# A change to a kernel

A Trainium2 kernel in Tile for eight cores. Each change is traced through the code before it is run; then its result is given, and at the end why.

## The inputs

From the reference program:

~~~python
kernel_name = 'mk_seq_preln_d1_jaxref_r8_27410b'
~~~

The reference program's inputs, by name, type and shape, before any split over the cores:

~~~text
L0_attn_hidden_states: bfloat16 [4, 512, 256]
L0_attn_norm1_w: bfloat16 [256]
L0_attn_in_proj_w: bfloat16 [256, 1288]
L0_attn_conv_w: bfloat16 [768, 4]
L0_attn_conv_b: bfloat16 [768]
L0_attn_dt_bias: bfloat16 [8]
L0_attn_A_log: bfloat16 [8]
L0_attn_D_param: bfloat16 [8]
L0_attn_mixer_norm_w: bfloat16 [512]
L0_attn_out_proj_w: bfloat16 [512, 256]
L0_attn_norm2_w: bfloat16 [256]
L0_attn_gate_w: bfloat16 [256, 704]
L0_attn_up_w: bfloat16 [256, 704]
L0_attn_down_w: bfloat16 [704, 256]
L0_ffn_gate_w: bfloat16 [256, 8]
L0_ffn_w1: bfloat16 [8, 256, 896]
L0_ffn_w2: bfloat16 [8, 896, 256]
L0_ffn_w3: bfloat16 [8, 256, 896]
~~~

## The kernel

This version passes the check below. Lines that stand in the diff are not repeated here, as marked.

~~~python
import concourse.bass as bass
import concourse.tile as tile
from concourse import mybir
from concourse.replica_groups import get_cc_xor_peer_info
F32 = mybir.dt.float32
BF = mybir.dt.bfloat16
I32 = mybir.dt.int32
ALU = mybir.AluOpType
ACT = mybir.ActivationFunctionType
AX = mybir.AxisListType
ENG = mybir.EngineType
NE = 8
CAP = 96
N_ARMS = 256
def input_shard_spec():
    return {"L0_attn_hidden_states": (("core_a", "core_b"), None, None)}
def kernel(tc, ins, outs):
# ... lines 18 to 24 stand in the diff
        tc.sbuf_pool(name="r", bufs=3) as rp,
        tc.psum_pool(name="ps", bufs=7) as pp,
        tc.psum_pool(name="pacc", bufs=1) as pa,
    ):
        def W(shape, dt, name):
            return wp.tile(shape, dt, name=name)
        def A(shape, dt, name, tag=None):
            return ap_.tile(shape, dt, name=name, tag=tag or name)
        def PS(shape=(128, 512), dt=F32):
            return pp.tile(list(shape), dt, name="ps", tag="ps")
        def rsqrt(dst, src, eps, name):
            n = dst.shape[1]
            x = A([128, n], F32, name + "_x")
            y = A([128, n], I32, name + "_y")
            t = A([128, n], F32, name + "_t")
            yf = y[:].bitcast(F32)
            def half(o):
                return [lambda: nc.vector.tensor_tensor(t[:], yf, yf, ALU.mult),
                        lambda: nc.vector.scalar_tensor_tensor(t[:], t[:], -0.5, x[:], ALU.mult, ALU.mult),
                        lambda: nc.vector.scalar_tensor_tensor(o, t[:], 1.5, yf, ALU.add, ALU.mult)]
            return [lambda: nc.vector.tensor_scalar(x[:], src, float(eps), None, ALU.add),
                    lambda: nc.vector.tensor_scalar(y[:], x[:].bitcast(I32), -0.5, float(0x5F3759DF), ALU.mult, ALU.add),
                    *half(yf), *half(dst)]
# ... lines 48 to 53 stand in the diff
        inw_src = g["in_proj_w"].rearrange("(k p) n -> p k n", p=128)
        Q.dma_start(out=inw[:, :, 512:1288], in_=inw_src[:, :, 512:1288])
        convw = W([128, 6, 4], BF, "convw")
# ... lines 57 to 62 stand in the diff
            eng.dma_start(out=t[:], in_=src[:].unsqueeze(0).to_broadcast((128, n)))
            return t
        def mask(name, dt, op, cm, step, base, n=128):
            t = W([128, n], dt, name)
            P.memset(t[:], 1.0)
            P.affine_select(out=t[:], in_=t[:], compare_op=op, fill=0.0, base=base,
                            pattern=[[step, n]], channel_multiplier=cm)
            return t
# ... lines 71 to 124 stand in the diff
        Q.dma_start(out=wg[:, :, 0:704], in_=g["gate_w"].rearrange("(k p) n -> p k n", p=128))
        Q.dma_start(out=wu[:, :, 0:704], in_=g["up_w"].rearrange("(k p) n -> p k n", p=128))
        Q.dma_start(out=wd[:, 0:5, :], in_=g["down_w"][0:640].rearrange("(k p) n -> p k n", p=128))
        Q.dma_start(out=wd[0:64, 5, :], in_=g["down_w"][640:704])
        fgw = W([128, 2, 8], BF, "fgw")
        Q.dma_start(out=fgw[:], in_=g["f_gate_w"].rearrange("(k p) n -> p k n", p=128))
        w1, w3, w2 = [], [], []
        for e in range(NE):
            w1.append(W([128, 2, 896], BF, f"w1_{e}"))
            w3.append(W([128, 2, 896], BF, f"w3_{e}"))
            w2.append(W([128, 7, 256], BF, f"w2_{e}"))
        def load_expert(e):
            Q.dma_start(out=w1[e][:], in_=g["f_w1"][e].rearrange("(k p) n -> p k n", p=128))
            Q.dma_start(out=w3[e][:], in_=g["f_w3"][e].rearrange("(k p) n -> p k n", p=128))
            Q.dma_start(out=w2[e][:], in_=g["f_w2"][e].rearrange("(k p) n -> p k n", p=128))
        load_expert(0)
        s_send = A([128, 512], BF, "s_send")
        s_recv = A([128, 512], BF, "s_recv")
# ... lines 143 to 149 stand in the diff
        acc = pa.tile([128, 2, 256], F32, name="acc")
        def warm(n, cols=256):
            for _ in range(n):
                T.matmul(acc[:].rearrange("p a b -> p (a b)")[:, 0:cols], zero[:, 0:128], zero[:, 0:cols], start=True, stop=True)
        def own(c):
            return xb[:, bass.ds(hb * 2 + c, 1), :].rearrange("p a d -> p (a d)")
        with (
            tc.collective(replica_groups=[list(range(8))], shared_outs=[s_recv[:], gath[:]], sems=2) as cc,
        ):
            st = A([128, 3, 6], F32, "st")
            mv = A([128, 3, 2], F32, "mv")
            for c in range(2):
                V.bn_stats(st[:, c, :], own(c))
            for c in range(2):
                V.bn_aggr(mv[:, c, :], st[:, c, :])
            V.bn_stats(st[:, 2, :], xb[:, 1, :])
            V.bn_aggr(mv[:, 2, :], st[:, 2, :])
            sc = A([128, 3], F32, "sc")
            r1 = A([128, 2], F32, "r1")
# ... lines 169 to 187 stand in the diff
            for i, c in ((1, 0), (2, 1), (0, 2)):
                for k in range(2):
                    T.transpose(hTp[:, k, 128 * i:128 * i + 128], h[:, c, 128 * k:128 * k + 128], ident[:])
            hT = A([128, 2, 260], BF, "hT")
# ... lines 192 to 197 stand in the diff
                for k in range(2):
                    T.matmul(dtp[:, c, :], hT[:, k, 4 + 128 * c:132 + 128 * c], inw[:, k, 1280:1288],
                             start=(k == 0), stop=(k == 1))
            def bcc(t, n=2):
                return t[:].unsqueeze(1).to_broadcast((128, n, 8))
            v = A([128, 2, 8], F32, "v")
            ex = A([128, 2, 8], F32, "ex")
            wv = A([128, 2, 8], F32, "wv")
            ln = A([128, 2, 8], F32, "ln")
            tt = A([128, 2, 8], F32, "tt")
            dt = A([128, 2, 8], F32, "dt")
            dA = A([128, 2, 8], F32, "dA")
            dAb = A([128, 2, 8], BF, "dAb")
            xbc = A([128, 6, 260], BF, "xbc", "b3b")
            def proj(t, eng):
                p = PS([128, 260])
                for k in range(2):
                    T.matmul(p[:], inw[:, k, 512 + 128 * t:640 + 128 * t], hT[:, k, :], start=(k == 0), stop=(k == 1))
                (V.tensor_copy if eng is V else S.copy)(xbc[:, t, :], p[:])
            V.tensor_tensor(v[:], dtp[:], bcc(dtb), ALU.add)
            mkdiag(1)
# ... lines 219 to 261 stand in the diff
                        T.matmul(p[:, 128 * t:128 * t + 128], xbc[:, t, 128 * c + 1 + j:128 * c + 129 + j],
# ... lines 263 to 274 stand in the diff
            V.tensor_tensor(dte[:, 1, :], dte[:, 0, :], e23[:, 1, 1, :], ALU.mult)
            def hbc(s):
# ... lines 277 to 293 stand in the diff
            gm = A([128, 2, 128], BF, "gm")
            V.tensor_tensor(gm[:], gp[:], tri_le[:].unsqueeze(1).to_broadcast((128, 2, 128)), ALU.mult)
            for arm in tc.SwitchCoreId([ENG.Pool], n=N_ARMS):
                peer = get_cc_xor_peer_info(arm.logical, 1, node_id_4=arm.node_id_4)
                cc.remote_dma(s_recv[:], s_send[:], remote_sem=cc.sems[0], pid=peer.peer_pid,
                              routing_id=peer.peer_routing_id, dma_engine_mask=peer.peer_dma_mask)
                cc.wait_inc(cc.sems[0], peer.peer_dma_mask.bit_count(), acquire=[s_recv[:]])
            P.tensor_tensor(xdec[:, 0], xs[:, 0], hbc(dte[:, 0, :]), ALU.mult)
            dummy = A([128, 16], BF, "dummy")
            Q.dma_start(out=dummy[:], in_=s_recv[:, 0:16])
            for e in range(1, NE):
                load_expert(e)
            sz = A([128, 4, 256], BF, "sz")
            for tp in range(2):
                p = PS([128, 2, 256])
                for i in range(2):
                    t = 2 * tp + i
                    for k in range(2):
                        T.matmul(p[:, i, :], inw[:, k, 128 * t:128 * t + 128], hT[:, k, 4:260],
# ... lines 313 to 318 stand in the diff
                c, lo = q // 2, 4 * (q % 2)
                p = PS([128, 4, 128])
                T.matmul(p[:], lhs[:], ta[:, c, :, lo:lo + 4].rearrange("p t h -> p h t"), start=True, stop=True)
# ... lines 322 to 370 stand in the diff
            h1 = A([128, 2, 256], F32, "h1")
            rr = A([128, 2], F32, "rr")
            ss2 = A([128, 2], F32, "ss2")
            rs1 = A([128, 2], F32, "rs1")
            junk = A([128, 2, 256], BF, "junk")
# ... lines 376 to 386 stand in the diff
                for t in range(4):
                    T.matmul(ops[c][:], gT[:, t, cs(c)], wout[:, t, :], start=(t == 0), stop=(t == 3))
            for c in range(2):
                for t in range(4):
                    T.matmul(ssp[:, c:c + 1], sq[:, t, cs(c)], ones[:, 0:1], start=(t == 0), stop=(t == 3))
            warm(3)
            S.activation(rr[:], ssp[:], ACT.Ln, bias=epsn[:, 0:1])
            S.activation(rr[:], rr[:], ACT.Exp, scale=-0.5)
            for c in range(2):
                V.scalar_tensor_tensor(h1[:, c, :], ops[c][:], rr[:, c:c + 1], res[:, c, :], ALU.mult, ALU.add)
                S.activation(junk[:, c, :], h1[:, c, :], ACT.Square, accum_out=ss2[:, c:c + 1])
            S.activation(rs1[:], ss2[:], ACT.Ln, bias=epsn[:, 1:2])
            S.activation(rs1[:], rs1[:], ACT.Exp, scale=-0.5)
            warm(10)
            S.preload_act_table_set("silu_and_others")
            gwf = W([128, 2, 8], F32, "gwf")
            gms = W([128, 8], F32, "gms")
            V.tensor_copy(gwf[:], fgw[:])
            h2p = PS([128, 2, 256], BF)
            for c in range(2):
                V.tensor_scalar(h2[:, c, :], h1[:, c, :], rs1[:, c:c + 1], None, ALU.mult)
                P.tensor_tensor(xhr[:, c, :], h1[:, c, :], xown[:, c, :], ALU.add)
                for k in range(2):
                    T.transpose(h2p[:, k, cs(c)], h2[:, c, 128 * k:128 * k + 128], ident[:])
            h2T = A([128, 2, 256], BF, "h2T")
            V.tensor_scalar(h2T[:, 0, :], h2p[:, 0, :], n2w32[:, 0:1], None, ALU.mult)
            V.tensor_scalar(h2T[:, 1, :], h2p[:, 1, :], n2w32[:, 1:2], None, ALU.mult)
            gmp = PS([128, 8])
            for k in range(2):
                T.matmul(gmp[:], ones32[:], gwf[:, k, :], start=(k == 0), stop=(k == 1))
            V.tensor_scalar(gms[:], gmp[:], 1.0 / 256, None, ALU.mult)
            V.tensor_tensor(gwf[:], gwf[:], gms[:].unsqueeze(1).to_broadcast((128, 2, 8)), ALU.subtract)
            aT = A([128, 6, 256], BF, "aT", "b3c")
            for q in range(3):
                pg = PS([128, 2, 256])
                pu = PS([128, 2, 256])
                for p, w in ((pg, wg), (pu, wu)):
                    for i in range(2):
                        t = 2 * q + i
                        for k in range(2):
                            T.matmul(p[:, i, :], w[:, k, 128 * t:128 * t + 128], h2T[:, k, :], start=(k == 0), stop=(k == 1))
                sg = rp.tile([128, 2, 256], BF, name="sg")
                S.activation(sg[:], pg[:], ACT.Silu)
                V.tensor_tensor(aT[:, 2 * q:2 * q + 2, :], pu[:], sg[:], ALU.mult)
            x2 = A([128, 2, 256], F32, "x2")
            x2p = PS([128, 2, 256])
            x2T = A([128, 2, 256], F32, "x2T")
            for c in range(2):
                p = PS([128, 256])
                for t in range(6):
                    T.matmul(p[:], aT[:, t, cs(c)], wd[:, t, :], start=(t == 0), stop=(t == 5))
                V.tensor_tensor(x2[:, c, :], p[:], xhr[:, c, :], ALU.add)
            st2 = A([128, 2, 6], F32, "st2")
            mv2 = A([128, 2, 2], F32, "mv2")
# ... lines 441 to 451 stand in the diff
                    T.matmul(lgp[:, c, :], x2T[:, k, cs(c)], gwf[:, k, :], start=(k == 0), stop=(k == 1))
            for c in range(2):
                V.bn_aggr(mv2[:, c, :], st2[:, c, :])
            newton = rsqrt(rs2[:], mv2[:, :, 1], 1e-5, "rs2")
            for _ in range(4):
                newton.pop(0)()
            m8 = A([128, 2, 8], F32, "m8")
            msk = A([128, 2, 8], BF, "msk")
            for c in range(2):
                V.max(m8[:, c, :], lgp[:, c, :])
            newton.pop(0)()
            for c in range(2):
                V.tensor_scalar(msk[:, c, :], lgp[:, c, :], m8[:, c, 1:2], None, ALU.is_ge)
            newton.pop(0)()
            newton.pop(0)()
            newton.pop(0)()
            posp = PS([128, 3, 8])
            warm(3)
            T.matmul(posp[:, 0, :], tri_le[:], msk[:, 0, :], start=True, stop=True)
            T.matmul(posp[:, 1, :], tri_le[:], msk[:, 1, :], start=True, stop=False)
            T.matmul(posp[:, 1, :], ones[:], msk[:, 0, :], start=False, stop=True)
            T.matmul(posp[:, 2, :], ones[:], msk[:, 0, :], start=True, stop=False)
            T.matmul(posp[:, 2, :], ones[:], msk[:, 1, :], start=False, stop=True)
            pos = A([128, 2, 8], F32, "pos")
            V.tensor_tensor(pos[:], posp[:, 0:2, :], msk[:], ALU.mult)
            nmr = A([128, 1], F32, "nmr")
            V.scalar_tensor_tensor(nmr[:], mv2[:, 1, 0:1], -1.0, rs2[:, 1:2], ALU.mult, ALU.mult)
            S.activation(xn2[:, 1, :], x2[:, 1, :], ACT.Identity, scale=rs2[:, 1:2], bias=nmr[:])
            V.tensor_scalar(xn2[:, 0, :], x2[:, 0, :], mv2[:, 0, 0:1], rs2[:, 0:1], ALU.subtract, ALU.mult)
            warm(4)
            G = A([128, 2, NE, CAP], BF, "G", "b3a")
            xg = A([128, 2, NE, CAP], BF, "xg", "b3b")
            GT = A([128, NE, 2, 128], BF, "GT", "b4b")
            gs = A([128, NE], F32, "gs")
            def onehot(e):
                for c in range(2):
                    V.tensor_scalar(G[:, c, e, :], iota1[:], pos[:, c, e:e + 1], None, ALU.is_equal)
            def gather(e):
                p = PS([128, 2, CAP])
                for k in range(2):
                    for c in range(2):
                        T.matmul(p[:, k, :], xn2[:, c, 128 * k:128 * k + 128], G[:, c, e, :], start=(c == 0), stop=(c == 1))
                S.copy(xg[:, :, e, :], p[:])
            def flip(e):
                p = PS([128, 2, 128], BF)
                for c in range(2):
                    T.transpose(p[0:CAP, c, :], G[:, c, e, :], ident[:])
                S.copy(GT[0:CAP, e], p[0:CAP])
            he = [None] * NE
            ys = [None] * NE
            def up(e):
                he[e] = rp.tile([128, 7, CAP], BF, name="he")
                for lo, hi in ((0, 4), (4, 7)):
                    n = hi - lo
                    p1 = PS([128, n, CAP])
                    p3 = PS([128, n, CAP])
                    for p, w in ((p1, w1[e]), (p3, w3[e])):
                        for t in range(lo, hi):
                            for k in range(2):
                                T.matmul(p[:, t - lo, :], w[:, k, 128 * t:128 * t + 128], xg[:, k, e, :],
                                         start=(k == 0), stop=(k == 1))
                    s1 = rp.tile([128, 4, CAP], BF, name="s1")
                    S.activation(s1[:, 0:n, :], p1[:], ACT.Silu)
                    V.tensor_tensor(he[e][:, lo:hi, :], p3[:], s1[:, 0:n, :], ALU.mult)
            def down(e):
                p = PS([128, 256])
                for t in range(7):
                    T.matmul(p[0:CAP, :], he[e][:, t, :], w2[e][:, t, :], start=(t == 0), stop=(t == 6))
                ys[e] = rp.tile([128, 256], BF, name="y")
                V.tensor_scalar(ys[e][0:CAP, :], p[0:CAP, :], gs[0:CAP, e:e + 1], None, ALU.mult)
            def combine(e):
                for c in range(2):
                    T.matmul(acc[:, c, :], GT[0:CAP, e, c, :], ys[e][0:CAP, :],
                             start=(e == 0 and c == 0), stop=(e == NE - 1), skip_group_check=True)
            msum = A([128, 2], F32, "msum")
            gate = A([128, 2, 8], F32, "gate")
            gateb = A([128, 2, 8], BF, "gateb")
            hr = A([128, 2], F32, "hr")
            mx = A([128, 1], F32, "mx")
            mxi = A([128, 1], I32, "mxi")
            onehot(0)
            gather(0)
            onehot(1)
            gather(1)
            onehot(2)
            V.tensor_tensor(msum[:], m8[:, :, 0], m8[:, :, 1], ALU.add)
            V.tensor_scalar(hr[:], rs2[:], 0.5, None, ALU.mult)
            for c in range(2):
                V.tensor_scalar(gate[:, c, :], lgp[:, c, :], 2.0, msum[:, c:c + 1], ALU.mult, ALU.subtract)
            up(0)
            gather(2)
            flip(0)
            V.reduce_max(mx[:], posp[:, 2, :], AX.X)
# ... lines 545 to 568 stand in the diff
            for c in range(2):
                V.tensor_tensor(osb[:, c, :], acc[:, c, :], x2[:, c, :], ALU.add)
            for arm in tc.SwitchCoreId([ENG.Pool], n=N_ARMS):
                rank = arm.logical % 8
                base = arm.logical - rank
                if rank:
                    peer = get_cc_xor_peer_info(arm.logical, rank, node_id_4=arm.node_id_4)
                    cc.remote_dma(gath[:, rank, :], osb[:].rearrange("p a b -> p (a b)"), remote_sem=cc.sems[1],
                                  pid=peer.peer_pid, routing_id=peer.peer_routing_id, dma_engine_mask=peer.peer_dma_mask)
                else:
                    total = sum(get_cc_xor_peer_info(base + r, r, node_id_4=arm.node_id_4).peer_dma_mask.bit_count()
                                for r in range(1, 8))
                    P.tensor_copy(gath[:, 0, :], osb[:].rearrange("p a b -> p (a b)"))
                    cc.wait_inc(cc.sems[1], total, acquire=[gath[:]])
        of = out[:, :, :].flatten_outer_dims().rearrange("(r c p) d -> p r c d", c=2, p=128)
        gv = gath[:].rearrange("p r (c d) -> p r c d", c=2)
        Q.dma_start(out=of[:, 0:4], in_=gv[:, 0:4])
        S.dma_start(out=of[:, 4:8], in_=gv[:, 4:8])
        ctx_m.__exit__(None, None, None)
~~~

## The check

Each version is built for the chip and then run in the instruction-level simulator with its race detector on. The run must end, and the outputs must be finite and agree with the reference within bounds. A version can fail by a data race, a semaphore race, a deadlock, NaN or inf, wrong values, a read of memory that it has not written, or a refusal by the build. The simulator fills memory that was never written with NaN and refuses most reads of bytes that still belong to an earlier tile. Tile gives a tile its slot at its first write; tiles of one tag take their slots in the order in which the code first writes them, while other ready work may be reordered; a deadlock over slots is found when the kernel is built. The race detector takes semaphore waits and drains, with what follows from them, as order. Queue order serves between TensorE's matmuls and transposes, except in the row-tile case below; on another engine it does not order a compute instruction's write after an earlier compute instruction's read, whatever the distance. It also counts as data races, when nothing orders them, two engines on one PSUM bank and 32-partition quadrant, reads included; two matmuls from different row tiles of one tiling mode into one bank and quadrant; and two Pool instructions in which different Q7 cores both read or both write the same 16 partitions, the cores being counted from each operand's start partition. A wait on an engine's compute instruction covers its earlier compute instructions. Most reads of SBUF or PSUM bytes last written under another tensor's name are refused, padding included.

## Change 1, to the kernel above

~~~diff
--- before.py
+++ after.py
@@ -18,7 +18,6 @@
     nc = tc.nc
     out = outs[0]
     g = {k.replace("L0_attn_", "").replace("L0_ffn_", "f_"): v for k, v in ins.items()}
-    hb = nc.vector.snap(nc.vector.partition_id() % 2)
     with (
         tc.sbuf_pool(name="w", bufs=1) as wp,
         tc.sbuf_pool(name="a", bufs=1) as ap_,
@@ -48,6 +47,7 @@
         V, S, T, P, Q = nc.vector, nc.scalar, nc.tensor, nc.gpsimd, nc.sync
         ctx_m = tc.manual_schedule(engines={ENG.PE, ENG.Activation, ENG.DVE, ENG.Pool, ENG.SP})
         ctx_m.__enter__()
+        hb = V.snap(V.partition_id() % 2)
         xb = W([128, 4, 256], BF, "xb")
         Q.dma_start(out=xb[:], in_=g["hidden_states"][0].rearrange("(j p) d -> p j d", p=128))
         inw = W([128, 2, 1288], BF, "inw")
@@ -57,6 +57,8 @@
         S.dma_start(out=convw[:], in_=g["conv_w"].rearrange("(t p) j -> p t j", p=128))
         n1w = W([128, 2], BF, "n1w")
         S.dma_start(out=n1w[:], in_=g["norm1_w"].rearrange("(k p) -> p k", p=128))
+        mnw = W([128, 4], BF, "mnw")
+        n2w = W([128, 2], BF, "n2w")
         S.preload_act_table_set("natural_log_exp_and_others")
         def bc_row(eng, name, src, n):
             t = W([128, n], BF, name)
@@ -71,54 +73,44 @@
         zero = W([128, 512], BF, "zero")
         V.memset(zero[:], 0.0)
         eps_sc = W([128, 2], F32, "eps")
-        P.memset(eps_sc[:, 0:1], 1e-11 / (1.0 + 1e-6))
-        P.memset(eps_sc[:, 1:2], 1e-5)
         epsn = W([128, 2], F32, "epsn")
-        P.memset(epsn[:, 0:1], 512e-6)
-        P.memset(epsn[:, 1:2], 256e-6)
-        flag = W([128, 2], F32, "flag")
-        P.memset(flag[:, 0:1], 0.0)
-        P.memset(flag[:, 1:2], 1.0)
+        flag = W([128, 2, 2], F32, "flag")
         ident = mask("ident", BF, ALU.is_equal, 1, -1, 0)
+        for t, i, val in ((eps_sc, 0, 1e-11 / (1.0 + 1e-6)), (eps_sc, 1, 1e-5), (epsn, 0, 512e-6), (epsn, 1, 256e-6)):
+            P.memset(t[:, i:i + 1], val)
+        for i in range(2):
+            for j in range(2):
+                P.memset(flag[:, i, j:j + 1], float(i == j))
         tri_le = mask("tri_le", BF, ALU.is_ge, -1, 1, 0)
         dtb = bc_row(P, "dtb", g["dt_bias"], 8)
         alog = bc_row(P, "alog", g["A_log"], 8)
         trix = W([128, 128, 8], BF, "trix")
+        sflag = A([128, 2], F32, "sflag")
+        V.tensor_copy(sflag[:], flag[:, bass.ds(1 - hb, 1), :].rearrange("p a b -> p (a b)"))
         V.tensor_copy(trix[:], tri_le[:].unsqueeze(2).to_broadcast((128, 128, 8)))
-        convw32 = W([128, 6, 4], F32, "convw32")
-        V.tensor_copy(convw32[:], convw[:])
-        diag = W([128, 6, 4, 128], BF, "diag")
-        def mkd(eng, t, j):
-            eng.tensor_scalar(diag[:, t, j, :], ident[:], convw32[:, t, j:j + 1], None, ALU.mult)
-        for t in (0, 1):
-            for j in range(4):
-                mkd(P, t, j)
-        cbT = W([128, 2], BF, "cbT")
-        P.dma_start(out=cbT[:], in_=g["conv_b"][512:768].rearrange("(k p) -> p k", p=128))
         tri_gt32 = mask("tri_gt32", F32, ALU.is_gt, 1, -1, 0)
         ones32 = W([128, 128], F32, "ones32")
         P.memset(ones32[:], 1.0)
+        row0 = mask("row0", BF, ALU.is_equal, 1, 0, 0)
+        cbrow = W([128, 512], BF, "cbrow")
+        P.memset(cbrow[:].bitcast(F32), 0.0)
+        P.dma_start(out=cbrow[0:1, :], in_=g["conv_b"][0:512].unsqueeze(0))
+        convw32 = W([128, 6, 4], F32, "convw32")
+        diag = W([128, 6, 4, 128], BF, "diag")
+        def mkd(eng, t, j):
+            if eng is S:
+                S.mul(diag[:, t, j, :], ident[:], convw32[:, t, j:j + 1])
+            else:
+                eng.tensor_scalar(diag[:, t, j, :], ident[:], convw32[:, t, j:j + 1], None, ALU.mult)
+        cbT = W([128, 2], BF, "cbT")
+        P.dma_start(out=cbT[:], in_=g["conv_b"][512:768].rearrange("(k p) -> p k", p=128))
+        dbc = bc_row(P, "dbc", g["D_param"], 8)
         tri_gt = mask("tri_gt", BF, ALU.is_gt, 1, -1, 0)
         ones = W([128, 128], BF, "ones")
         P.memset(ones[:], 1.0)
-        row0 = mask("row0", BF, ALU.is_equal, 1, 0, 0)
-        cbrow = W([128, 512], BF, "cbrow")
-        V.memset(cbrow[:], 0.0)
-        P.dma_start(out=cbrow[0:1, :], in_=g["conv_b"][0:512].unsqueeze(0))
-        dbc = bc_row(P, "dbc", g["D_param"], 8)
-        mnw = W([128, 4], BF, "mnw")
-        P.dma_start(out=mnw[:], in_=g["mixer_norm_w"].rearrange("(k p) -> p k", p=128))
-        n2w = W([128, 2], BF, "n2w")
-        P.dma_start(out=n2w[:], in_=g["norm2_w"].rearrange("(k p) -> p k", p=128))
         wg = W([128, 2, 768], BF, "wg")
         wu = W([128, 2, 768], BF, "wu")
         wd = W([128, 6, 256], BF, "wd")
-        P.memset(wg[:, :, 704:768], 0.0)
-        P.memset(wu[:, :, 704:768], 0.0)
-        P.memset(wd[64:128, 5, :], 0.0)
-        ident32 = mask("ident32", F32, ALU.is_equal, 1, -1, 0)
-        iota1 = W([128, CAP], BF, "iota1")
-        P.iota(iota1[:], pattern=[[1, CAP]], base=1, channel_multiplier=0, allow_small_or_imprecise_dtypes=True)
         Q.dma_start(out=inw[:, :, 0:512], in_=inw_src[:, :, 0:512])
         wout0 = W([128, 4, 256], BF, "wout0")
         Q.dma_start(out=wout0[:], in_=g["out_proj_w"].rearrange("(k p) n -> p k n", p=128))
@@ -143,7 +135,7 @@
         osb = A([128, 2, 256], BF, "osb")
         gath = A([128, 8, 512], BF, "gath")
         P.memset(gath[:].rearrange("p a b -> p (a b)").bitcast(F32), 0.0)
-        diags = [(t, j) for t in (4, 5, 2, 3) for j in range(4)]
+        diags = [(t, j) for t in (0, 4, 2, 3) for j in range(4)]
         def mkdiag(n):
             for _ in range(min(n, len(diags))):
                 mkd(V, *diags.pop(0))
@@ -169,19 +161,26 @@
             var = mv[:, :, 1]
             S.activation(sc[:], var, ACT.Ln, bias=eps_sc[:, 0:1])
             S.activation(sc[:], sc[:], ACT.Exp, scale=-0.5)
-            S.activation(r1[:], mv[:, 0:2, 1], ACT.Ln, bias=eps_sc[:, 1:2])
-            S.activation(r1[:], r1[:], ACT.Exp, scale=-0.5)
             negA = A([128, 8], F32, "negA")
             S.activation(negA[:], alog[:], ACT.Exp)
             n1w32 = W([128, 2], F32, "n1w32")
             V.tensor_scalar(n1w32[:], n1w[:], (1.0 + 1e-6) ** -0.5, None, ALU.mult)
-            sflag = A([128, 1], F32, "sflag")
-            V.tensor_copy(sflag[:], flag[:, bass.ds(1 - hb, 1)])
+            V.tensor_copy(convw32[:], convw[:])
+            for j in range(4):
+                mkd(P, 1, j)
+            P.dma_start(out=mnw[:], in_=g["mixer_norm_w"].rearrange("(k p) -> p k", p=128))
+            P.dma_start(out=n2w[:], in_=g["norm2_w"].rearrange("(k p) -> p k", p=128))
+            P.memset(wg[:, :, 704:768], 0.0)
+            P.memset(wu[:, :, 704:768], 0.0)
+            P.memset(wd[64:128, 5, :], 0.0)
+            ident32 = mask("ident32", F32, ALU.is_equal, 1, -1, 0)
+            iota1 = W([128, CAP], BF, "iota1")
+            P.iota(iota1[:], pattern=[[1, CAP]], base=1, channel_multiplier=0, allow_small_or_imprecise_dtypes=True)
             mkdiag(2)
             h = A([128, 3, 256], BF, "h")
             for c in range(2):
                 V.tensor_scalar(h[:, c, :], own(c), mv[:, c, 0:1], sc[:, c:c + 1], ALU.subtract, ALU.mult)
-            V.tensor_scalar(sc[:, 2:3], sc[:, 2:3], flag[:, bass.ds(hb, 1)], None, ALU.mult)
+            V.tensor_tensor(sc[:, 2:3], sc[:, 2:3], sflag[:, 0:1], ALU.mult)
             V.tensor_scalar(h[:, 2, :], xb[:, 1, :], mv[:, 2, 0:1], sc[:, 2:3], ALU.subtract, ALU.mult)
             hTp = PS([128, 2, 384], BF)
             warm(12, 512)
@@ -192,6 +191,9 @@
             mkdiag(4)
             V.tensor_scalar(hT[:, 0, :], hTp[:, 0, 124:384], n1w32[:, 0:1], None, ALU.mult)
             S.mul(hT[:, 1, :], hTp[:, 1, 124:384], n1w32[:, 1:2])
+            for j in range(4):
+                mkd(S, 5, j)
+            S.activation(r1[:], mv[:, 0:2, 1], ACT.Ln, bias=eps_sc[:, 1:2])
             warm(3)
             dtp = PS([128, 2, 8])
             for c in range(2):
@@ -219,43 +221,45 @@
             V.scalar_tensor_tensor(tt[:], v[:], -1.0, v[:], ALU.mult, ALU.min)
             S.activation(ex[:], tt[:], ACT.Exp)
             mkdiag(2)
-            proj(4, V)
+            proj(0, V)
             V.tensor_scalar(wv[:], ex[:], 1.0, None, ALU.add)
             S.activation(ln[:], wv[:], ACT.Ln)
             mkdiag(1)
             V.scalar_tensor_tensor(tt[:], wv[:], 1.0, ex[:], ALU.subtract, ALU.subtract)
             mkdiag(1)
             V.scalar_tensor_tensor(tt[:], v[:], 0.0, tt[:], ALU.max, ALU.subtract)
-            proj(5, S)
+            proj(1, S)
             mkdiag(1)
             V.tensor_tensor(dt[:], ln[:], tt[:], ALU.add)
             mkdiag(1)
             V.scalar_tensor_tensor(dA[:], dt[:], -1.0, bcc(negA), ALU.mult, ALU.mult)
             V.tensor_copy(dAb[:], dA[:])
-            proj(0, V)
+            proj(4, V)
             e23p = PS([128, 2, 16])
             T.matmul(e23p[:, 0, :], tri_gt32[:], dA[:].rearrange("p a b -> p (a b)"), start=True, stop=True)
             T.matmul(e23p[:, 1, :], ones32[:], dA[:].rearrange("p a b -> p (a b)"), start=True, stop=True)
             e23 = A([128, 2, 2, 8], F32, "e23")
             S.activation(e23[:].rearrange("p a b c -> p a (b c)"), e23p[:], ACT.Exp)
-            proj(1, S)
-            mkdiag(2)
-            proj(2, V)
-            proj(3, S)
+            S.activation(r1[:], r1[:], ACT.Exp, scale=-0.5)
+            proj(2, S)
+            proj(3, V)
+            proj(5, S)
             S.preload_act_table_set("silu_and_others")
             mkdiag(24)
+            ta = A([128, 2, 128, 8], BF, "ta", "b4a")
+            V.tensor_tensor(ta[:, 0], trix[:], dAb[:, 0, :].unsqueeze(1).to_broadcast((128, 128, 8)), ALU.mult)
+            DI = W([128, 8, 128], BF, "DI")
+            dbc32 = W([128, 8], F32, "dbc32")
+            V.tensor_copy(dbc32[:], dbc[:])
+            for hh in range(8):
+                V.tensor_scalar(DI[:, hh, :], ident[:], dbc32[:, hh:hh + 1], None, ALU.mult)
             warm(2)
             cb32 = W([128, 2], F32, "cb32")
             V.tensor_copy(cb32[:], cbT[:])
             bT = A([128, 256], BF, "bT")
             cT = A([128, 256], BF, "cT")
-            for t, dst in ((4, bT), (5, cT)):
-                p = PS([128, 256])
-                for j in range(4):
-                    T.matmul(p[:], diag[:, t, j, :], xbc[:, t, 1 + j:257 + j], start=(j == 0), stop=(j == 3))
-                S.activation(dst[:], p[:], ACT.Silu, bias=cb32[:, t - 4:t - 3])
             xs = A([128, 2, 8, 64], BF, "xs")
-            for c in range(2):
+            def conv_x(c):
                 p = PS([128, 512])
                 for t in range(4):
                     for j in range(4):
@@ -263,12 +267,19 @@
                                  diag[:, t, j, :], start=(t == 0 and j == 0), stop=False, skip_group_check=True)
                 T.matmul(p[:], row0[:], cbrow[:], start=False, stop=True, skip_group_check=True)
                 S.activation(xs[:, c].rearrange("p a b -> p (a b)"), p[:], ACT.Silu)
-                if c == 0:
-                    btok = A([128, 2, 128], BF, "btok")
-                    bp = PS([128, 2, 128], BF)
-                    for c2 in range(2):
-                        T.transpose(bp[:, c2, :], bT[:, 128 * c2:128 * c2 + 128], ident[:])
-                    V.tensor_copy(btok[:], bp[:])
+            def conv_bc(t, dst):
+                p = PS([128, 256])
+                for j in range(4):
+                    T.matmul(p[:], diag[:, t, j, :], xbc[:, t, 1 + j:257 + j], start=(j == 0), stop=(j == 3))
+                S.activation(dst[:], p[:], ACT.Silu, bias=cb32[:, t - 4:t - 3])
+            conv_x(0)
+            conv_bc(4, bT)
+            conv_x(1)
+            btok = A([128, 2, 128], BF, "btok")
+            bp = PS([128, 2, 128], BF)
+            for c in range(2):
+                T.transpose(bp[:, c, :], bT[:, 128 * c:128 * c + 128], ident[:])
+            conv_bc(5, cT)
             dte = A([128, 3, 8], F32, "dte")
             V.tensor_tensor(dte[:, 0, :], dt[:, 0, :], e23[:, 0, 0, :], ALU.mult)
             V.tensor_tensor(dte[:, 2, :], dt[:, 1, :], e23[:, 0, 1, :], ALU.mult)
@@ -277,17 +288,16 @@
                 return s.unsqueeze(2).to_broadcast((128, 8, 64))
             xdec = A([128, 3, 8, 64], BF, "xdec", "b3a")
             xdt = A([128, 2, 8, 64], BF, "xdt")
-            for i, c in ((1, 0), (2, 1)):
-                V.tensor_tensor(xdec[:, i], xs[:, c], hbc(dte[:, i, :]), ALU.mult)
+            V.tensor_tensor(xdec[:, 1], xs[:, 0], hbc(dte[:, 1, :]), ALU.mult)
+            V.tensor_copy(btok[:], bp[:])
+            V.tensor_tensor(xdec[:, 2], xs[:, 1], hbc(dte[:, 2, :]), ALU.mult)
             P.tensor_tensor(xdt[:, 0], xs[:, 0], hbc(dt[:, 0, :]), ALU.mult)
             P.tensor_tensor(xdt[:, 1], xs[:, 1], hbc(dt[:, 1, :]), ALU.mult)
             sp = PS([128, 512])
             T.matmul(sp[:], btok[:, 0, :], xdec[:, 1].rearrange("p a b -> p (a b)"), start=True, stop=False)
             T.matmul(sp[:], btok[:, 1, :], xdec[:, 2].rearrange("p a b -> p (a b)"), start=False, stop=True)
-            S.mul(s_send[:], sp[:], sflag[:, 0:1])
-            ta = A([128, 2, 128, 8], BF, "ta", "b4a")
-            for c in range(2):
-                V.tensor_tensor(ta[:, c], trix[:], dAb[:, c, :].unsqueeze(1).to_broadcast((128, 128, 8)), ALU.mult)
+            S.mul(s_send[:], sp[:], sflag[:, 1:2])
+            V.tensor_tensor(ta[:, 1], trix[:], dAb[:, 1, :].unsqueeze(1).to_broadcast((128, 128, 8)), ALU.mult)
             gp = PS([128, 2, 128])
             for c in range(2):
                 T.matmul(gp[:, c, :], bT[:, 128 * c:128 * c + 128], cT[:, 128 * c:128 * c + 128], start=True, stop=True)
@@ -313,6 +323,18 @@
                                  start=(k == 0), stop=(k == 1))
                 S.activation(sz[:, 2 * tp:2 * tp + 2, :], p[:], ACT.Silu)
             S.preload_act_table_set("natural_log_exp_and_others")
+            wout = W([128, 4, 256], BF, "wout")
+            mnw32 = W([128, 4], F32, "mnw32")
+            n2w32 = W([128, 2], F32, "n2w32")
+            V.tensor_scalar(mnw32[:], mnw[:], 512.0 ** 0.5, None, ALU.mult)
+            V.tensor_scalar(n2w32[:], n2w[:], 16.0, None, ALU.mult)
+            for k in range(4):
+                V.tensor_scalar(wout[:, k, :], wout0[:, k, :], mnw32[:, k:k + 1], None, ALU.mult)
+            res = A([128, 2, 256], F32, "res")
+            xown = A([128, 2, 256], BF, "xown")
+            for c in range(2):
+                V.tensor_scalar(res[:, c, :], own(c), mv[:, c, 0:1], r1[:, c:c + 1], ALU.subtract, ALU.mult)
+                V.tensor_copy(xown[:, c, :], own(c))
             Lm = A([128, 2, 8, 128], BF, "Lm", "b4b")
             Ea = A([128, 2, 8, 128], BF, "Ea", "b4c")
             def segs(q, lhs, dst):
@@ -322,49 +344,30 @@
                 S.activation(dst[:, c, lo:lo + 4, :], p[:], ACT.Exp)
             M = A([128, 2, 8, 128], BF, "M", "b4d")
             ce = A([128, 2, 8, 128], BF, "ce")
-            DI = W([128, 8, 128], BF, "DI")
-            dbc32 = W([128, 8], F32, "dbc32")
-            V.tensor_copy(dbc32[:], dbc[:])
-            wout = W([128, 4, 256], BF, "wout")
-            mnw32 = W([128, 4], F32, "mnw32")
-            V.tensor_scalar(mnw32[:], mnw[:], 512.0 ** 0.5, None, ALU.mult)
-            n2w32 = W([128, 2], F32, "n2w32")
-            V.tensor_scalar(n2w32[:], n2w[:], 16.0, None, ALU.mult)
-            for hh in range(8):
-                V.tensor_scalar(DI[:, hh, :], ident[:], dbc32[:, hh:hh + 1], None, ALU.mult)
             yp = [PS([128, 4, 128]) for _ in range(2)]
             def yo(c, hh):
                 return yp[c][64 * (hh % 2):64 * (hh % 2) + 64, hh // 2, :]
             for c in range(2):
                 for hh in range(8):
                     T.matmul(yo(c, hh), xs[:, c, hh, :], DI[:, hh, :], start=(hh < 2), stop=False, skip_group_check=True)
-            res = A([128, 2, 256], F32, "res")
-            xown = A([128, 2, 256], BF, "xown")
-            s0 = A([128, 8, 64], BF, "s0")
-            ced = A([128, 8, 128], BF, "ced")
+            s1d = A([128, 8, 64], F32, "s1d")
+            sprev = A([128, 8, 64], BF, "sprev")
+            P.tensor_tensor(s1d[:], s_recv[:].rearrange("p (a b) -> p a b", b=64), hbc(e23[:, 1, 0, :]), ALU.mult)
             def cs(c):
                 return slice(128 * c, 128 * c + 128)
             for q in range(4):
                 segs(q, tri_gt, Lm)
             s0p = PS([128, 512])
             T.matmul(s0p[:], btok[:, 0, :], xdec[:, 0].rearrange("p a b -> p (a b)"), start=True, stop=True)
-            V.tensor_copy(s0[:].rearrange("p a b -> p (a b)"), s0p[:])
-            for k in range(4):
-                V.tensor_scalar(wout[:, k, :], wout0[:, k, :], mnw32[:, k:k + 1], None, ALU.mult)
             for q in (2, 3, 0, 1):
                 segs(q, ones, Ea)
+            V.tensor_tensor(sprev[:], s0p[:].rearrange("p (a b) -> p a b", b=64), s1d[:], ALU.add)
+            warm(8)
             for c in range(2):
                 V.tensor_tensor(M[:, c], Lm[:, c], gm[:, c, :].unsqueeze(1).to_broadcast((128, 8, 128)), ALU.mult)
                 for hh in range(8):
                     T.matmul(yo(c, hh), xdt[:, c, hh, :], M[:, c, hh, :], start=False, stop=False, skip_group_check=True)
-            V.tensor_tensor(ce[:, 1], Ea[:, 1], cT[:, cs(1)].unsqueeze(1).to_broadcast((128, 8, 128)), ALU.mult)
-            for hh in range(8):
-                T.matmul(yo(1, hh), s0[:, hh, :], ce[:, 1, hh, :], start=False, stop=False, skip_group_check=True)
-            V.tensor_tensor(ce[:, 0], Ea[:, 0], cT[:, cs(0)].unsqueeze(1).to_broadcast((128, 8, 128)), ALU.mult)
-            V.tensor_tensor(ced[:], ce[:, 1], e23[:, 1, 0, :].unsqueeze(2).to_broadcast((128, 8, 128)), ALU.mult)
-            for c in range(2):
-                V.tensor_scalar(res[:, c, :], own(c), mv[:, c, 0:1], r1[:, c:c + 1], ALU.subtract, ALU.mult)
-                V.tensor_copy(xown[:, c, :], own(c))
+            warm(4)
             gT = A([128, 4, 256], BF, "gT")
             sq = A([128, 4, 256], BF, "sq")
             ssp = PS([128, 2])
@@ -376,11 +379,12 @@
             xhr = A([128, 2, 256], F32, "xhr")
             h2 = A([128, 2, 256], BF, "h2")
             ops = [None, None]
-            for c in range(2):
+            for c in (1, 0):
+                V.tensor_tensor(ce[:, c], Ea[:, c], cT[:, cs(c)].unsqueeze(1).to_broadcast((128, 8, 128)), ALU.mult)
                 for hh in range(8):
-                    T.matmul(yo(c, hh), s_recv[:, 64 * hh:64 * hh + 64], ced[:, hh, :] if c else ce[:, 0, hh, :],
+                    T.matmul(yo(c, hh), sprev[:, hh, :] if c else s_recv[:, 64 * hh:64 * hh + 64], ce[:, c, hh, :],
                              start=False, stop=(hh >= 6), skip_group_check=True)
-            for c in range(2):
+            for c in (1, 0):
                 V.tensor_tensor(gT[:, :, cs(c)], yp[c][:], sz[:, :, cs(c)], ALU.mult)
                 S.activation(sq[:, :, cs(c)], gT[:, :, cs(c)], ACT.Square)
                 ops[c] = PS([128, 256])
@@ -441,11 +445,11 @@
             rs2 = A([128, 2], F32, "rs2")
             xn2 = A([128, 2, 256], BF, "xn2")
             lgp = PS([128, 2, 8])
-            warm(2)
             for c in range(2):
                 for k in range(2):
                     T.transpose(x2p[:, k, cs(c)], x2[:, c, 128 * k:128 * k + 128], ident32[:])
                 S.copy(x2T[:, :, cs(c)], x2p[:, :, cs(c)])
+                warm(2)
                 V.bn_stats(st2[:, c, :], x2[:, c, :])
             for c in range(2):
                 for k in range(2):
@@ -545,24 +549,28 @@
             V.tensor_scalar(mxi[:], mx[:], float(CAP), None, ALU.is_gt)
             for c in range(2):
                 S.activation(gate[:, c, :], gate[:, c, :], ACT.Tanh, scale=hr[:, c:c + 1])
-            for e in range(3, 8):
-                onehot(e)
             V.tensor_scalar(gate[:], gate[:], 0.5, 0.5, ALU.mult, ALU.add)
             V.tensor_tensor(gateb[:], gate[:], msk[:], ALU.mult)
-            for e in range(1, NE):
+            onehot(3)
+            up(1)
+            for e in range(4, 8):
+                onehot(e)
+            gather(3)
+            flip(1)
+            gsp = PS([128, NE])
+            for e in range(2, NE):
                 up(e)
                 if e + 2 < NE:
                     gather(e + 2)
                 flip(e)
-                if e == 1:
-                    gsp = PS([128, NE])
+                if e == 2:
                     for e2 in range(NE):
                         for c in range(2):
                             T.matmul(gsp[0:CAP, e2:e2 + 1], G[:, c, e2, :], gateb[:, c, e2:e2 + 1], start=(c == 0), stop=(c == 1))
                     V.tensor_copy(gs[0:CAP, :], gsp[0:CAP, :])
+                    down(0)
                 down(e - 1)
-                if e > 1:
-                    combine(e - 2)
+                combine(e - 2)
             combine(NE - 2)
             down(NE - 1)
             combine(NE - 1)
~~~

### Trace

1. Hunks in order.
- `hb` snap moves inside the manual schedule, now through `V`.
- `mnw`, `n2w` are allocated early. Their DMAs move later on Pool.
- Setup: `flag` becomes [128,2,2]; `sflag` becomes [128,2] and is copied early. `cbrow` is zeroed by Pool through an F32 view. `convw32`'s copy moves, and the `mkd(P, ...)` calls for t=0,1 go. The `wg`/`wu`/`wd` pads, `ident32` and `iota1` move later.
- `diags` covers t = 0,4,2,3.
- Collective head: `r1` Ln is delayed; `convw32` copy, `mkd(P,1,j)` and the moved Pool work arrive; `sc[:,2:3]` is scaled by `sflag[:,0:1]`.
- `mkd(S,5,j)` is added, with `r1` Ln after it.
- The `proj` order changes; `r1` Exp moves later; `ta[:,0]` and `DI` move up; `conv_x`/`conv_bc` replace loops.
- `btok` copy sits between the `xdec` products; `s_send` uses `sflag[:,1:2]`; `ta[:,1]` follows.
- `wout`, `res`, `xown` move up. `s0`/`ced` are replaced by `s1d` (F32, on Pool) and `sprev`. `c` runs (1, 0).
- `warm(2)` moves into the x2 loop.
- The expert pipeline is re-staggered: rp tags `he`, `s1`, `y`, and PSUM tag `ps`.

2. Is the flag logic still right? `P.memset(flag[:, i, j:j + 1], float(i == j))` makes an identity. `sflag` takes row `1 - hb`. For hb=0 that is row 1, (0,1): column 0 gives 0 for the halo scale `sc[:,2:3]`, column 1 gives 1 for the send. For hb=1 it is (1,0). The old code used `flag[hb]` = 0 or 1 for the halo and `flag[1-hb]` = 1 or 0 for the send. The values agree. All four bytes groups are written by Pool before V's copy. `hb` is used only in V accesses: `own(c)` and the `flag` read.

3. Are all 24 diagonals built before use? The V list has 16 entries. The calls take 2, 4, 1, 2, 1, 1, 1, 1 = 13, then `mkdiag(24)` takes the last 3. Pool builds t=1 and ScalarE t=5, so 0 to 5 are all covered. `V.tensor_copy(convw32[:], convw[:])` precedes `mkd(P, 1, j)`, the first `mkdiag(2)` and `mkd(S, 5, j)` in the code. The ScalarE form multiplies by a [128,1] operand; the Trainium skill states that ACTIVATE accepts per-partition scale operands from SBUF. `conv_x(0)` comes after the last `mkdiag`.

4. Can the moved Pool work form a cycle with V? Pool stops at `mkd(P,1,0)` for `convw32`. V reaches that copy after the stats, `n1w32` and setup copies. Those need `flag`, `tri_le` and DMAs, all issued earlier on Pool or elsewhere. No later Pool instruction is needed, so no cycle exists.

5. Are moved buffers written before reading? `mnw` and `n2w` are loaded before `mnw32` and `n2w32`. The `wg`/`wu` columns 704:768 and `wd[64:128,5]` are zeroed before the aT stage; the Q loads touch 0:704 and partitions 0:64, disjoint. `ident32` and `iota1` precede the x2 transposes and `onehot`. `cbrow` as [128,256] F32 covers exactly 512 bf16 columns, and `P.dma_start(out=cbrow[0:1, :]...` follows; Tile tracks the overlap and waits.

6. Is `r1` disturbed? Ln reads `mv[:,0:2,1]` with `eps_sc[:,1:2]`. Exp runs after `e23`'s Exp and before `S.preload_act_table_set("silu_and_others")`. Both fall under the log/exp set. `res` reads `r1` later on V.

7. PSUM slots through the convolution: tag `ps` has seven banks. In first-write order come hTp, dtp, proj(0), proj(1), proj(4), e23p, proj(2), proj(3), proj(5). Each is drained by an S or V instruction right behind it. Then follow conv_x(0), bT, conv_x(1), bp, cT, sp, gp.
`bp` is drained by `V.tensor_copy(btok[:], bp[:])`, which follows `xdec[:,1]`; that needs `xs[:,0]`, the first Silu. `sp` needs `btok` and `xdec[:,2]`; nothing ahead of them on V needs `sp`. No hold exceeds the bank count.

8. Is the state algebra the same? Before, chunk 1 added `s0·ce1` and `s_recv·(ce1·e23[:,1,0,:])`. `e23[:,1,0,h]` comes from an all-ones matmul, so it is equal on every partition and depends only on the head. Moving it onto the state is exact up to rounding: `sprev = s0p + s_recv·e23`. Chunk 0 still uses `s_recv` with `ce[:,0]`.
`s1d` is written by Pool from SBUF tensors only, so Pool touches no PSUM. V's `sprev` has one PSUM input, `s0p`, within the skill's limit of one.

9. Is Pool's read of `s_recv` ordered after the arrival? `cc.wait_inc(cc.sems[0], ..., acquire=[s_recv[:]])` sits earlier on Pool itself, before `xdec[:,0]` and `s1d`. The peer's send depends on its own `sp`, never on its receipt, so the two cores do not wait in a ring. No increment or wait count changed.

10. Banks around `segs`: `yp` holds two; `s0p` is one and waits for `sprev` on V. Four banks remain for the four Ea tiles, each freed by ScalarE's Exp. V reaches `sprev` after `wout`, `res` and `xown`, none of which need Ea. The M products follow. `ssp` and two `ops` need three banks after `s0p` is freed. In the (1, 0) loop both `yp` tiles get their stop for hh 6 and 7, one per partition half, before V reads them through Tile's dependencies.

11. Space: removed `s0` 1,024 and `ced` 2,048 bytes per partition; added `sprev` 1,024 and `s1d` 2,048. `flag` and `sflag` grow by 8 and 4 bytes. Effectively level.

12. Expert pipeline. `up`: 0, 1, then 2 to 7. `gather`: 0,1,2,3, then e+2 for e=2..5 gives 4..7. `flip`: 0,1,2..7. e=2 runs `down(0)`, `down(1)`, `combine(0)`; e=5 runs `down(4)`, `combine(3)`; e=7 runs `down(6)`, `combine(5)`. The tail gives combine 6, down 7, combine 7. Each expert appears once.

13. Does `he` with three slots suffice? At up(2), he0, he1 and he2 fill all three. up(3) needs one; `down(0)`, which frees he0, stands before it on TensorE in e=2. Middle trip up(5): he4 alone is live. `ys` holds at most two before a combine. No slot cycle.

14. `gsp` is first written in e=2, after `onehot` 4 to 7 and `gateb` in V order. `posp` is released by `reduce_max` after up(0), and `lgp` by the gate lines before it. V's `gate` waits on Tanh, and ScalarE's earlier work needs only TensorE results that do not wait on that V line. `gs` is copied before `down(0)`'s scaling.

15. Could `warm` damage `acc`? All warms precede `combine(0)`, whose c=0 matmul has `start=True`. The skill says this clears the whole bank's bits, so c=1 overwrites. The moved `warm(2)` writes only `acc`; the `x2p` same-bank PE and ScalarE pair is serialized by Tile.

16. Weighing: no fault was found. The riskiest new access is Pool's read of `s_recv` for `s1d`, closed by the `acquire=[s_recv[:]]` wait ahead of it on Pool; next is the three-slot `he` rotation, closed by `down(0)` before `up(3)`. The forecast is that the version passes.

Verdict before the run: it passes the check (chance of passing: 88 in 100).

### Result

The version passed the check.

## Why change 1 passed

A near version read memory that it had not written, or went out of bounds:

~~~text
concourse.bass_interp.WorkerFailure: Worker process crashed during simulation: 1 (exit code 1), 2 (exit code 1), 3 (exit code 1), 4 (exit code 1), 5 (exit code 1), 6 (exit code 1), 7 (exit code 1), 8 (exit code 1)
Worker 1 raised RuntimeError: Attempt to read data for sbuf tensor convw32_162 (id: 26) accessed memory that's uninitialized
(The other workers' errors are in this exception's `raised`, and on stderr.)
~~~

From that version to this one:

~~~diff
--- before.py
+++ after.py
@@ -135,15 +135,5 @@
         osb = A([128, 2, 256], BF, "osb")
         gath = A([128, 8, 512], BF, "gath")
-        for j in range(4):
-            mkd(P, 1, j)
         P.memset(gath[:].rearrange("p a b -> p (a b)").bitcast(F32), 0.0)
-        P.dma_start(out=mnw[:], in_=g["mixer_norm_w"].rearrange("(k p) -> p k", p=128))
-        P.dma_start(out=n2w[:], in_=g["norm2_w"].rearrange("(k p) -> p k", p=128))
-        P.memset(wg[:, :, 704:768], 0.0)
-        P.memset(wu[:, :, 704:768], 0.0)
-        P.memset(wd[64:128, 5, :], 0.0)
-        ident32 = mask("ident32", F32, ALU.is_equal, 1, -1, 0)
-        iota1 = W([128, CAP], BF, "iota1")
-        P.iota(iota1[:], pattern=[[1, CAP]], base=1, channel_multiplier=0, allow_small_or_imprecise_dtypes=True)
         diags = [(t, j) for t in (0, 4, 2, 3) for j in range(4)]
         def mkdiag(n):
@@ -172,6 +162,4 @@
             S.activation(sc[:], var, ACT.Ln, bias=eps_sc[:, 0:1])
             S.activation(sc[:], sc[:], ACT.Exp, scale=-0.5)
-            for j in range(2):
-                mkd(S, 5, j)
             negA = A([128, 8], F32, "negA")
             S.activation(negA[:], alog[:], ACT.Exp)
@@ -179,4 +167,14 @@
             V.tensor_scalar(n1w32[:], n1w[:], (1.0 + 1e-6) ** -0.5, None, ALU.mult)
             V.tensor_copy(convw32[:], convw[:])
+            for j in range(4):
+                mkd(P, 1, j)
+            P.dma_start(out=mnw[:], in_=g["mixer_norm_w"].rearrange("(k p) -> p k", p=128))
+            P.dma_start(out=n2w[:], in_=g["norm2_w"].rearrange("(k p) -> p k", p=128))
+            P.memset(wg[:, :, 704:768], 0.0)
+            P.memset(wu[:, :, 704:768], 0.0)
+            P.memset(wd[64:128, 5, :], 0.0)
+            ident32 = mask("ident32", F32, ALU.is_equal, 1, -1, 0)
+            iota1 = W([128, CAP], BF, "iota1")
+            P.iota(iota1[:], pattern=[[1, CAP]], base=1, channel_multiplier=0, allow_small_or_imprecise_dtypes=True)
             mkdiag(2)
             h = A([128, 3, 256], BF, "h")
@@ -194,5 +192,5 @@
             V.tensor_scalar(hT[:, 0, :], hTp[:, 0, 124:384], n1w32[:, 0:1], None, ALU.mult)
             S.mul(hT[:, 1, :], hTp[:, 1, 124:384], n1w32[:, 1:2])
-            for j in range(2, 4):
+            for j in range(4):
                 mkd(S, 5, j)
             S.activation(r1[:], mv[:, 0:2, 1], ACT.Ln, bias=eps_sc[:, 1:2])
~~~

The place most easily broken is the scale table `convw32`. Its copy, `V.tensor_copy(convw32[:], convw[:])`, was moved from setup down into the collective block, behind the statistics. Every reader had to stand below it: the Pool diagonals `mkd(P, 1, j)`, the ScalarE diagonals `mkd(S, 5, j)` and all `mkdiag` calls. In the passing version each stands after the copy in the code, so Tile records a read after a write and makes Pool and ScalarE wait for V's copy.

The near version shows what this placement prevents. There `mkd(P, 1, j)` stood before `P.memset(gath...` and two `mkd(S, 5, j)` calls stood before `negA`, all above the copy. A read traced before the write gets no dependency on it, and the bytes had not been written yet: the message names `convw32_162` as "uninitialized". It does not name the reader; likely it is Pool's or ScalarE's `mkd`. The differing lines move both groups below the copy. The rule, that unwritten memory may as a rule not be read, comes from the check and the message; that dependencies follow traced accesses comes from the code's framework.

On a chip. No chip run of this version is shown, and a pass in the simulator leaves that open.

The trace in hindsight. The forecast was right. Step 3 decided it, by putting `convw32`'s copy ahead of `mkd(P, 1, j)`, the first `mkdiag(2)` and `mkd(S, 5, j)`; its count, 13 then 3 of 16, is correct.

Step 9 is false: "`cc.wait_inc(...)` sits earlier on Pool itself". By default that call executes nothing and holds no engine; the `acquire=[s_recv[:]]` makes the later `s1d` read wait. Step 16 repeats it with "wait ahead of it on Pool".

Step 13 is true: "`ys` holds at most two before a combine". In e=2, `down(0)` and `down(1)` give two, and the tail has `combine(NE - 2)` before `down(NE - 1)`, so no more than two are held there either.

The pass settles the slot doubts at the build and the arrival doubts in the simulator.

To carry over. When a change delays the copy that fills a shared table, check that every reader on every engine, including helper calls such as `mkd`, is written after that copy.
